# A change to a kernel

A Trainium2 kernel in raw Bass. Each change is traced through the code before it is run; then its result is given, and at the end why.

## The inputs

The reference program's inputs, by name, type and shape:

~~~text
x: float32 [16, 128, 256]
ctx_512: float32 [16, 128, 128]
itok_BxS2xS_0_7: int32 [16, 128, 128]
L0_attn_W_Q: float32 [16, 256, 64]
L0_attn_b_Q: float32 [16, 64]
L0_attn_W_K: float32 [16, 256, 64]
L0_attn_b_K: float32 [16, 64]
L0_attn_W_V: float32 [16, 256, 64]
L0_attn_b_V: float32 [16, 64]
L0_attn_W_O: float32 [16, 64, 256]
L0_attn_b_O: float32 [256]
L0_xattn_proj_in: float32 [8, 512, 256]
L0_xattn_proj_out: float32 [8, 256, 512]
L0_ffn_router_w: float32 [256, 16]
L0_ffn_wg_r: float32 [16, 256, 64]
L0_ffn_wu_r: float32 [16, 256, 64]
L0_ffn_wd_r: float32 [16, 64, 256]
L0_ffn_wg_s: float32 [2, 256, 128]
L0_ffn_wu_s: float32 [2, 256, 128]
L0_ffn_wd_s: float32 [2, 128, 256]
L1_attn_Wqkv: float32 [256, 768]
L1_attn_Wproj: float32 [256, 256]
L1_attn_bproj: float32 [256]
L1_xattn_Wq: float32 [256, 256]
L1_xattn_bq: float32 [256]
L1_xattn_Wk: float32 [128, 256]
L1_xattn_bk: float32 [256]
L1_xattn_Wv: float32 [128, 256]
L1_xattn_bv: float32 [256]
L1_xattn_Wo: float32 [256, 256]
L1_xattn_bo: float32 [256]
L1_ffn_gate_w: float32 [8, 256]
L1_ffn_gate_b: float32 [8]
L1_ffn_rms_w: float32 [8]
L1_ffn_w1: float32 [8, 256, 512]
L1_ffn_b1: float32 [8, 512]
L1_ffn_w2: float32 [8, 512, 256]
L1_ffn_b2: float32 [8, 256]
~~~

## The kernel

This version passes the check below. Parts that the changes do not touch are left out, as marked.

~~~python
import math
import concourse.bass as bass
from concourse import mybir
DT = mybir.dt
F32, F32R, BF16, I32 = DT.float32, DT.float32r, DT.bfloat16, DT.int32
ACT = mybir.ActivationFunctionType
ALU = mybir.AluOpType
AX = mybir.AxisListType
P = 128
B, S, D = 16, 128, 256
DC = D // P
GB = 4
NG = B // GB
GT = GB * S
H = 16
QH = 4
NQ = GB * H // QH
E_OUT, E_HID = 8, 512
HC = E_HID // P
R_N, R_MID, SH_HID = 16, 64, 256
# ... lines 21 to 25 left out
HD = 16
# ... lines 27 to 29 left out
class Region:
    def __init__(self, nc, start, size):
        self.nc, self.start, self.at, self.end = nc, start, start, start + size
    def place(self, name, shape, dt):
        size = 1
        for n in shape[1:]:
            size *= n
        size = (size * (2 if dt == BF16 else 4) + 31) // 32 * 32
        t = self.nc.alloc_sbuf_tensor_at(name, shape, dt, offset=self.at)
        self.at += size
        assert self.at <= self.end, (name, self.at - self.start)
        return t
    def again(self):
        return Region(self.nc, self.start, self.end - self.start)
class Stage:
    pass
def router_products(nc, out, xh, xl, w, n):
    both = [w[:, i, :, :].rearrange("p t n -> p (t n)") for i in range(DC)]
    nc.tensor.matmul(out, xh[0], both[0], start=True, stop=False)
    for i in range(DC):
        nc.tensor.matmul(out[:, 0:n], xl[i], w[:, i, 0, :], start=False, stop=False)
    return nc.tensor.matmul(out, xh[1], both[1], start=False, stop=True)
# ... lines 52 to 57 left out
def program(nc, x_in, ctxT_in, itokT_in, w_a1, w_e1i, w_e1o, w_ffn, w_a4, w_a5, w_e6i, w_e6o,
# ... lines 59 to 63 left out
    KB = 1024
    keep = Region(nc, base, 34 * KB)
    r3 = Region(nc, keep.end, 16 * KB)
    r1 = Region(nc, r3.end, 64 * KB)
    r2 = Region(nc, r1.end, nc.sbuf_usable_end - r1.end - 64)
# ... lines 69 to 76 left out
    gates = keep.place("gates", [P, B, E_OUT], F32)
    bq5 = keep.place("bq5", [P, DC], F32)
    rw = keep.place("rw", [P, DC, 2, R_N], F32R)
    gw = keep.place("gw", [P, DC, 2, E_OUT], F32R)
# ... lines 81 to 93 left out
    ps = nc.alloc_psum_tensor("ps", [P, 8, GT], F32)
    def pair(region, name, shape):
        return region.place(name + "_h", shape, F32R), region.place(name + "_l", shape, F32R)
    wA1 = pair(r1, "wA1", [P, 8 * RAW])
    r1b = r1.again()
    FU = (2 * DC + 2) * FC * P // 8
    wF = pair(r1b, "wF", [P, 8 * FU])
    r1c = r1.again()
    n_Qs = r1c.place("nQs", [P, PAIRS, GB, S], F32R)
    a5_at = r1c.at
    wA5 = pair(r1c, "wA5", [P, 1536])
    slots6 = [pair(r1c, f"w6_{i}", [P, 2 * RAW]) for i in range(2)]
    n_XB = r1c.place("nXB", [P, GB, D], F32)
    n_at = r2.end // 32 * 32 - 32 * KB - 2 * GB * H * ZW * 4
    n_end = Region(nc, n_at, r2.end - n_at)
# ... lines 109 to 111 left out
    wA4 = pair(r3, "wA4", [P, 2048])
# ... lines 113 to 118 left out
    b2rows = r3b.place("b2rows", [P, E_OUT, D], F32)
    b2sum = r3b.place("b2sum", [P, D], F32)
    ebase = r3b.place("ebase", [P, GB, E_OUT], F32)
    lgT = r3b.place("lgT", [P, 2, GT], F32)
# ... lines 123 to 154 left out
    wo4 = Region(nc, r3.start + (2048 + 1536) * 4, 2 * KB).place("wo4", [P, DC * D], F32)
    wo5 = Region(nc, a5_at + (1536 + 1024) * 4, 2 * KB).place("wo5", [P, DC * D], F32)
# ... lines 157 to 160 left out
    GW, WT, NGW, NP = 2, 2 * S, B // 2, 2 * B
    W = Stage()
# ... lines 163 to 170 left out
    W.XT = [pair(m, "wXT0", [P, DC, WT]), None]
    W.V[0] = m.place("wV0", [P, GW, H, 64], F32)
    m2_hidden_at = w_slot(1)
    m.at += 8 * KB
# ... lines 175 to 177 left out
    W.zT = pair(m, "wzT", [P, 8, S])
# ... lines 179 to 183 left out
    W.XT[1] = pair(m, "wXT1", [P, DC, WT])
    a1_raw = raw + [Region(nc, m2_hidden_at + 4 * i * KB, 4 * KB).place(f"a1raw{i + 2}", [P, RAW], F32) for i in range(6)]
    a1_loaded = raw_loaded + [sem(f"a1_loaded{i + 2}") for i in range(6)]
    W.s = signals("w", "g_full xt_hi g_evac bq_ready s_full s_max p_exp rec_done p_ready pt_full pt_ready z_full zt_hi zt_ready "
# ... lines 188 to 193 left out
    def w_of_step(p):
# ... lines 195 to 197 left out
        own, later = [("v", (G, j)) for j in range(4)], G + 1 < NGW
        q, key = ([(kind, (G + 1, j)) for j in range(4)] if later else [] for kind in "qk")
        if not later:
            return ([own[0:1], own[1:2], [], own[2:3]], [own[3:4], [], [], []], [[], [], [], []], [[], [], [], []])[k]
        return ([own[0:1], own[1:2], [("x", (G + 1, 0))], own[2:3]],
                [q[0:1], q[1:2], [], q[2:3]],
                [q[3:4], key[0:1], [], key[1:2]],
                [key[2:3], key[3:4], [], own[3:4]])[k]
# ... lines 206 to 219 left out
    def w_sync(sp):
        s = W.s
        for j in range(NG):
            if j >= 2:
                sp.wait_ge(s["gates_done"], (j - 1) * GB * E_OUT)
            load_ctx(sp, j, ctxg1[:, j % 2, :, :].rearrange("p b s -> p (b s)"), W.ctx_loaded[j % 2])
            sp.dma_start(itokg[:, j % 2, :, :].rearrange("p b s -> p (b s)"),
                         itokT_in[:, j * GT:(j + 1) * GT]).then_inc(W.ctx_loaded[j % 2], 16)
    def load_ctx(sp, g, to, done):
        sp.dma_start(to, ctxT_in[:, bass.ds(g * GT, GT)]).then_inc(done, 16)
    def w_pool(pool):
        s = W.s
        for p in range(NP + 6):
# ... lines 233 to 239 left out
            if 0 <= p - 1 < NP:
                pool.wait_ge(s["rec_done"], p)
                for half in range(2):
                    own = W.Pr[:, (p - 1) % 3, half, :, :]
                    scale = W.rec[:, (p - 1) % 3, half * QH:(half + 1) * QH]
                    nc.gpsimd.tensor_tensor(own, own, scale.unsqueeze(2).broadcast_to([P, QH, S]), ALU.mult).then_inc(s["p_ready"], 1)
# ... lines 246 to 249 left out
    def w_tensor(pe, after):
# ... lines 251 to 263 left out
        def project(G, kind, j):
            w, unit = (w_q, 0) if kind == "q" else (w_k, 2)
            xh, xl = W.XT[G % 2]
# ... lines 267 to 277 left out
        def project_v(G, j):
            b, half = divmod(j, 2)
            xh, xl = W.XT[G % 2]
# ... lines 281 to 373 left out
    def w_scalar(act, after):
        s = W.s
        def x_hi(G):
            F = w_fill(G, "x")
            act.wait_ge(s["g_full"], F + 1)
            nc.scalar.activation(W.XT[G % 2][0][:, :, :].rearrange("p a b -> p (a b)"), ps[:, WG0 + F % 2, :],
                                 ACT.Identity).then_inc(s["xt_hi"], 1)
# ... lines 381 to 388 left out
        def transposed_p(n):
            act.wait_ge(s["pt_full"], n + 1)
            nc.scalar.activation(W.PT[:, n % 2, :, :].rearrange("p a b -> p (a b)"), ps[:, WTB[n % 2], :],
                                 ACT.Identity).then_inc(s["pt_ready"], 1)
        def z_hi(p):
            act.wait_ge(s["z_full"], p + 1)
            nc.scalar.activation(W.zT[0][:, p % 2 * 4:p % 2 * 4 + 4, :].rearrange("p a b -> p (a b)"), ps[:, WZB, :],
                                 ACT.Identity).then_inc(s["zt_hi"], 1)
        x_hi(0)
        for k in A1_BY_ACT:
            act.wait_ge(a1_loaded[k], 16)
            nc.scalar.activation(wA1[0][:, k * RAW:(k + 1) * RAW], a1_raw[k][:, :], ACT.Identity).then_inc(split_act, 1)
# ... lines 401 to 420 left out
    def w_vector(v, link, split_first, extra, c2, after):
        s = W.s
        def fill(kind, i):
# ... lines 424 to 426 left out
            if kind == "x":
                v.wait_ge(s["xt_hi"], G + 1)
                xh, xl = (x[:, :, :].rearrange("p a b -> p (a b)") for x in W.XT[G % 2])
                last = nc.vector.tensor_tensor(xl, bank, xh.bitcast(F32), ALU.subtract)
            else:
# ... lines 432 to 440 left out
                else:
# ... lines 442 to 444 left out
                    last = nc.vector.tensor_tensor(W.V[G % 2][:, b, half * 8:(half + 1) * 8, :],
                                                   bank.rearrange("p (h e) -> p h e", h=8),
                                                   bv1[:, half * GT:(half + 1) * GT].rearrange("p (h e) -> p h e", h=8), ALU.add)
# ... lines 448 to 455 left out
        def z_lo(p):
            v.wait_ge(s["zt_hi"], p + 1)
            own = slice(p % 2 * 4, p % 2 * 4 + 4)
            nc.vector.tensor_tensor(W.zT[1][:, own, :].rearrange("p a b -> p (a b)"), ps[:, WZB, :],
                                    W.zT[0][:, own, :].rearrange("p a b -> p (a b)").bitcast(F32), ALU.subtract).then_inc(s["zt_ready"], 1)
        def gates_of(p, part):
# ... lines 462 to 465 left out
            for e in range(4 * u + 2 * part, 4 * u + 2 * part + 2):
                nc.vector.scalar_tensor_tensor(junk[:, :], itokg[:, j % 2, b % GB, :], float(e), ctxg1[:, j % 2, b % GB, :],
                                               ALU.is_equal, ALU.mult, accum_out=gates[:, b, e:e + 1]).then_inc(s["gates_done"], 1)
                v.wait_ge(s["gates_done"], b * E_OUT + e + 1)
# ... lines 470 to 517 left out
                fill(kind, i)
            for kind, i in w_following(p):
                if kind == "w":
                    split_unit(v, c2.first, i, cut(c2.slot0, i * RAW, RAW), RAW)
                elif kind == "x":
                    mix_transposed_x(v, c2, i)
                else:
                    after["u"](0, i)
        for b in range(B):
            if 2 * b + 5 >= NP + 5:
                norm_a(b)
                norm_b(b)
        v.wait_ge(s["x_done"], B)
    NU = 2 * NG * HC
    NG_STEPS = 13
    def mix_setup(tag, gelu, win, wout, first, pair0, per):
        c = Stage()
# ... lines 535 to 545 stand in the diff
            c.t1 = r3b.place(tag + "t1", [P, B], F32)
            c.t2 = r3b.place(tag + "t2", [P, B], F32)
            c.b1 = r3b.place(tag + "b1", [P, 2, HC], F32)
        else:
            c.slots = [pair(m, f"{tag}w{i}", [P, 2 * RAW]) for i in range(2)]
            c.slot0 = [Region(nc, r1.start + at * KB, 8 * KB).place(f"{tag}w{at}", [P, 2 * RAW], F32R) for at in (8, 40)]
        c.end, c.n = m.at, [0]
        c.s = signals(tag, "g_full xt_hi g_evac u_full hi_ready lo_ready d_full comb_done ln_var rstd_ready x_done "
                           "logits lt_taken lg_back lg_taken ex_ready step b1_ready b2_step half_full")
        return c
    M2 = mix_setup("m2", False, w_e1i, w_e1o, U_E0, U_PAIR, 6)
    M6 = mix_setup("m6", True, w_e6i, w_e6o, U_E6, U_PAIR6, 4)
    def load_unit(sp, base, k, src, ncols):
        sp.wait_ge(prep_done, base + (k - 1))
        sp.dma_start(raw[k % 2][:, 0:ncols], src).then_inc(raw_loaded[k % 2], 16)
    def split_unit(v, base, k, w, ncols, on=nc.vector, quarter=None, whole=None):
        v.wait_ge(raw_loaded[k % 2], (base + (k - k % 2)) * 8 + 16)
# ... lines 563 to 568 left out
        if whole is not None:
# ... lines 570 to 583 left out
    def mix_sync(sp, c):
        with sp.Fori(0, E_OUT // 2) as i:
            base = i * c.per + c.pair0
            odd, even = i * 2 + 1, (i * 2 + 2) % E_OUT
            load_unit(sp, base, 0, c.win[bass.ds(odd, 1)].rearrange("a p n -> (a p) n"), RAW)
            load_unit(sp, base, 1, c.wout[bass.ds(odd, 1)].rearrange("a p n -> (a p) n"), RAW)
            if not c.gelu:
# ... lines 591 to 595 left out
    def mix_order(c):
        start = [] if c.gelu else [("d", 0), ("d", 1)]
        beside = {7: [("b", 1), ("g", (1, 0))], 9: [("g", (1, 1))], 13: [("g", (2, 2))], 17: [("g", (3, 2))]} if c.gelu else {}
        for u in range(M_EARLY, NU):
# ... lines 600 to 602 left out
            if c.gelu and u == 6:
                start.append(("l", NG - 1))
            start.append(("d", u - 2))
            if u == 5:
                start += [("x", 6), ("x", 7)]
            start += beside.get(u, [])
            if u % HC == 2 and u >= HC + 2 and (c.gelu or u != HC + 2):
                start.append(("c", u // HC - 1))
            elif u == 2 * HC and not c.gelu:
                start.append(("c", 0))
        return start
    def mix_x_bank(c, k):
        return 5 if c.gelu and k < M_EARLY_X else 4 + k % 2
    def mix_tensor_parts(pe, c):
        def transposed_x(k):
            g, ch = divmod(k, DC)
            if ch == 0:
                pe.wait_ge(*((N.s["x_done"], (NG + g + 1) * GB) if c.gelu else (W.s["x_done"], (g + 1) * GB)))
            if k < 2 and not c.gelu:
# ... lines 622 to 628 stand in the diff
                pe.wait_ge(c.s["lt_taken"], NG - 1)
            pe.wait_ge(c.s["g_evac"], k + (2 if c.gelu and k < M_EARLY_X else 1))
            for j in range(GB):
# ... lines 632 to 646 stand in the diff
                last = nc.tensor.transpose(ps[:, 5, j * 2 * E_OUT:(j + 1) * 2 * E_OUT],
                                           lgT[0:2 * E_OUT, j // GB, j % GB * S:(j % GB + 1) * S], ident[0:2 * E_OUT, 0:2 * E_OUT])
            last.then_inc(c.s["lg_back"], 1)
        def up(i, u):
            e2, r = divmod(u, NG * HC)
            g, ch = divmod(r, HC)
            first = type(i) is int
            if first and ch == 0 and e2 == 0:
                pe.wait_ge(c.s["g_evac"], (g + 1) * DC + 2)
            if first and u < 2 and not c.gelu:
                pe.wait_ge(W.s["p_exp"], 2 * NP - 1 + u)
            if first and u == 0:
                pe.wait_ge(prep_done, c.first + 1)
            elif r == 0:
                pe.wait_ge(prep_done, i * c.per + (c.pair0 + 2 * e2))
            slot = c.slot0 if first and e2 == 0 else c.slots[e2]
            wh, wl = (t[:, 0:RAW].rearrange("p (k n) -> p k n", k=DC) for t in slot)
# ... lines 664 to 670 stand in the diff
            q, ch = divmod(u, HC)
            if type(i) is int and u == 0:
                pe.wait_ge(prep_done, c.pair0)
            pe.wait_ge(c.s["lo_ready"], i * NU + u + 3)
            if ch == 0:
                pe.wait_ge(c.s["comb_done"], i * (2 * B) + GB * (q + 1))
            slot = c.slot0 if type(i) is int and e2 == 0 else c.slots[e2]
            wh, wl = (t[:, RAW:2 * RAW].rearrange("p (k n) -> p k n", k=HC) for t in slot)
            for j in range(GB):
                acc = ps[:, (2, 6)[q % 2] + j // 2, (j % 2) * D:(j % 2 + 1) * D]
                last = split3(nc, acc, c.hT[0][:, ch, j * S:(j + 1) * S], c.hT[1][:, ch, j * S:(j + 1) * S],
                              wh[:, ch, :], wl[:, ch, :], ch == 0 and j % 2 == 0, ch == HC - 1 and j % 2 == 1,
                              skip_group_check=True)
                if halves and j % 2 == 1:
                    last.then_inc(c.s["half_full"], 1)
            if ch == HC - 1 and not halves:
                last.then_inc(c.s["d_full"], 1)
        return {"x": transposed_x, "l": logits, "b": logits_back, "u": up, "d": down}
    def mix_tensor(pe, c, parts, between=None):
        for kind, k in mix_order(c):
            if kind in "xlb":
                parts[kind](k)
            elif kind in "ud":
                parts[kind](0, k)
        up, down = parts["u"], parts["d"]
        with pe.Fori(1, E_OUT // 2) as i:
            for u in range(NU):
# ... lines 698 to 706 stand in the diff
            e2, ch = u // (NG * HC), u % HC
            if c.gelu and u == 0:
                act.wait_ge(c.s["b1_ready"], i + 1)
            act.wait_ge(c.s["u_full"], i * NU + u + 1)
            if c.gelu:
                bias = c.b1[:, e2, ch:ch + 1]
                nc.scalar.activation(c.h32[:, u % 2, :], ps[:, u % 2, :], ACT.Gelu, bias=bias)
                nc.scalar.activation(c.hT[0][:, ch, :], ps[:, u % 2, :], ACT.Gelu, bias=bias).then_inc(c.s["hi_ready"], 1)
            else:
                nc.scalar.activation(c.hT[0][:, ch, :], ps[:, u % 2, :], ACT.Relu).then_inc(c.s["hi_ready"], 1)
# ... lines 717 to 723 stand in the diff
        for kind, k in mix_order(c):
            if kind == "x":
                parts["x"](k)
            elif kind == "u":
                hidden(0, k)
        with act.Fori(1, E_OUT // 2) as i:
            for u in range(NU):
                hidden(i, u)
    def mix_pool(pool, c):
        if c.gelu:
            gate_root(pool, c, 1)
            pool.wait_ge(c.s["b2_step"], 4)
            pool.wait_ge(c.s["step"], NG_STEPS + 8)
            for g in range(2, NG):
                own = slice(g * GB, (g + 1) * GB)
                nc.gpsimd.tensor_tensor(c.ex[:, own, :], ebase[:, :, :], c.lg[:, own, :], ALU.pow).then_inc(c.s["ex_ready"], 1)
        groups = [slice(g * GB, (g + 1) * GB) for g in range(NG)]
        if c.gelu:
            groups[NG - 1:] = [slice(B - GB, B - 2), slice(B - 2, B)]
        for g, own in enumerate(groups):
            pool.wait_ge(c.s["ln_var"], g + 1)
            nc.gpsimd.tensor_tensor(rstd[:, own], veps[:, own], mhalf[:, own], ALU.pow).then_inc(c.s["rstd_ready"], 1)
    def gate_root(pool, c, half):
        own = slice(half * 8, half * 8 + 8)
        pool.wait_ge(c.s["step"], half * NG_STEPS + 4)
        nc.gpsimd.tensor_tensor(c.t2[:, own], c.t1[:, own], mhalf[:, own], ALU.pow).then_inc(c.s["rstd_ready"], 1)
# ... lines 750 to 757 left out
    def copy_logits(v, c, g):
        v.wait_ge(c.s["logits"], g + 1)
        nc.vector.tensor_copy(lgT[0:2 * E_OUT, g % 2, :], ps[0:2 * E_OUT, 5, :]).then_inc(c.s["lt_taken"], 1)
    def take_logits(v, c, half):
        v.wait_ge(c.s["lg_back"], half + 1)
        nc.vector.reduce_sum(c.ex[:, half * 8:half * 8 + 8, :],
                             ps[:, 5, 0:2 * GB * 2 * E_OUT].rearrange("p (b t e) -> p b e t", b=2 * GB, t=2), AX.X).then_inc(c.s["lg_taken"], 1)
    def gate_scale(v, c, at, part):
# ... lines 766 to 770 left out
        own = slice(at * GB, (at + 1) * GB) if part == 2 and at >= 2 else slice(at * 8, at * 8 + 8)
        lg, ex, t1, t2 = c.lg[:, own, :], c.ex[:, own, :], c.t1[:, own], c.t2[:, own]
        n_own = own.stop - own.start
        def over(t):
            return t.unsqueeze(2).broadcast_to([P, n_own, E_OUT])
        def across(row):
            return row.unsqueeze(1).broadcast_to([P, n_own, row.shape[1]])
        if part == 0:
# ... lines 779 to 783 left out
            step(nc.vector.tensor_scalar(t1, t1, 1.0 / E_OUT, 2.0 ** -23, ALU.mult, ALU.add))
        elif part == 1:
            v.wait_ge(c.s["rstd_ready"], half + 1)
            step(nc.vector.tensor_tensor(lg, lg, over(t2), ALU.mult))
            step(nc.vector.tensor_tensor(lg, lg, across(row_rms), ALU.mult))
            step(nc.vector.reduce_max(t1, lg, AX.X))
            step(nc.vector.tensor_tensor(lg, lg, over(t1), ALU.subtract))
            assert c.n[0] == half * NG_STEPS + 8
        else:
            v.wait_ge(c.s["ex_ready"], at if at >= 2 else 1)
            step(nc.vector.reduce_sum(t1, ex, AX.X))
            step(nc.vector.reciprocal(t2, t1))
            step(nc.vector.tensor_scalar(t1, t2, 1e-6, None, ALU.add))
            step(nc.vector.reciprocal(t1, t1))
            step(nc.vector.tensor_tensor(ng[:, own], t1, t2, ALU.mult))
    def mix_vector_start(v, c):
        v.sem_inc(c.s["g_evac"], 2)
        v.sem_inc(c.s["lo_ready"], 2)
        v.sem_inc(c.s["comb_done"], (1 if c.gelu else 2) * GB)
# ... lines 803 to 809 stand in the diff
            nc.vector.tensor_scalar(c.b1[:, :, :].rearrange("p a b -> p (a b)"), col_b1[:, bass.ds(i * (2 * HC), 2 * HC)],
                                    1.0, None, ALU.mult).then_inc(c.s["b1_ready"], 1)
    def mix_vector_parts(v, c):
        def hidden(i, u):
            ch = u % HC
            v.wait_ge(c.s["hi_ready"], i * NU + u + 1)
            if c.gelu:
                last = nc.vector.tensor_tensor(c.hT[1][:, ch, :], c.h32[:, u % 2, :], c.hT[0][:, ch, :].bitcast(F32), ALU.subtract)
            else:
                last = nc.vector.scalar_tensor_tensor(c.hT[1][:, ch, :], ps[:, u % 2, :], 0.0,
                                                      c.hT[0][:, ch, :].bitcast(F32), ALU.max, ALU.subtract)
            last.then_inc(c.s["lo_ready"], 1)
        def weights(i, u):
            base = i * c.per + c.pair0
            if u in (3, 5):
                k = (u - 3) // 2
                split_unit(v, base, k, cut(c.slots[1], k * RAW, RAW), RAW)
            if u in (8, 12) and not c.gelu:
# ... lines 828 to 833 left out
    def mix_vector(v, c, parts, beside=None, between=None):
# ... lines 835 to 843 left out
        def combine(i, q):
            e2, g = divmod(q, NG)
            if c.gelu and type(i) is int and i == 0 and e2 == 1:
                add_biases(g)
            v.wait_ge(c.s["d_full"], i * (2 * NG) + q + 1)
            for j in range(GB):
                t = g * GB + j
                gate = ng[:, t:t + 1] if c.gelu else gates[:, t, bass.ds(i * 2 + e2, 1)]
                acc = ps[:, (2, 6)[q % 2] + j // 2, (j % 2) * D:(j % 2 + 1) * D]
                nc.vector.scalar_tensor_tensor(X[:, t, :], acc, gate, X[:, t, :], ALU.mult, ALU.add).then_inc(c.s["comb_done"], 1)
        def stats_of(g):
            seqs = range(g * GB, (g + 1) * GB)
            v.wait_ge(c.s["comb_done"], (E_OUT - 1) * B + (g + 1) * GB + 2 * GB)
            for t in seqs:
                n[0] += 1
                nc.vector.bn_stats(stats[:, t, :], X[:, t, :]).then_inc(c.s["step"], 1)
            v.wait_ge(c.s["step"], n[0])
            for t in seqs:
                n[0] += 1
                nc.vector.bn_aggr(mv[:, t, :], stats[:, t, :]).then_inc(c.s["step"], 1)
            v.wait_ge(c.s["step"], n[0])
            own = slice(g * GB, (g + 1) * GB)
            nc.vector.tensor_scalar(veps[:, own].unsqueeze(2), mv[:, own, 1:2], LN_EPS, None, ALU.add).then_inc(c.s["ln_var"], 1)
        def normalise(g):
            v.wait_ge(c.s["rstd_ready"], g + (3 if c.gelu else 1))
            for t in range(g * GB, (g + 1) * GB):
                nc.vector.tensor_scalar(X[:, t, :], X[:, t, :], mv[:, t, 0:1], rstd[:, t:t + 1],
                                        ALU.subtract, ALU.mult).then_inc(c.s["x_done"], 1)
        for kind, k in mix_order(c):
# ... lines 873 to 883 left out
            elif kind == "c":
                combine(0, k)
        if c.gelu:
            add_biases(NG - 1)
        if beside:
            beside()
        with v.Fori(1, E_OUT // 2 - 1) as i:
            mix_biases(c, i)
            for u in range(NU):
                hidden(i, u)
                if u % HC == 2:
                    combine(i, u // HC - 1)
                weights(i, u)
        i = E_OUT // 2 - 1
        mix_biases(c, i)
        for u in range(NU):
            hidden(i, u)
            q = u // HC - 1
            if u % HC == 2:
                combine(i, q)
                if q >= NG:
                    stats_of(q - NG)
# ... lines 906 to 920 stand in the diff
            v.wait_ge(c.s["half_full"], h + 1)
            for j, t in enumerate(of_half(h)):
                nc.vector.scalar_tensor_tensor(X[:, t, :], ps[:, 6 + h, j * D:(j + 1) * D], ng[:, t:t + 1], X[:, t, :],
                                               ALU.mult, ALU.add).then_inc(c.s["comb_done"], 1)
        def stats_half(h):
            v.wait_ge(c.s["comb_done"], E_OUT * B - GB + 2 * (h + 1) + 2 * GB)
            for t in of_half(h):
                n[0] += 1
                nc.vector.bn_stats(stats[:, t, :], X[:, t, :]).then_inc(c.s["step"], 1)
            v.wait_ge(c.s["step"], n[0])
            for t in of_half(h):
                n[0] += 1
                nc.vector.bn_aggr(mv[:, t, :], stats[:, t, :]).then_inc(c.s["step"], 1)
            v.wait_ge(c.s["step"], n[0])
            own = slice(of_half(h).start, of_half(h).stop)
            nc.vector.tensor_scalar(veps[:, own].unsqueeze(2), mv[:, own, 1:2], LN_EPS, None, ALU.add).then_inc(c.s["ln_var"], 1)
        def normalise_half(h):
# ... lines 938 to 950 left out
    F3.XT = pair(m, "f3XT", [P, DC, GT])
    F3.gs = m.place("f3gs", [P, 2, GT], F32)
    F3.tt = m.place("f3tt", [P, 2, GT], F32)
    F3.h32 = m.place("f3h32", [P, 2, GT], F32)
    F3.combT = m.place("f3combT", [P, GT], F32R)
# ... lines 956 to 962 left out
    F3.hT = pair(m, "f3hT", [P, 3, GT])
    F3.r = m.place("f3r", [P, GB, D], F32)
    m2 = Region(nc, M2.end, r2.end - M2.end)
    F3.sel32 = m2.place("f3sel32", [P, FC - SC, P], F32)
    F3.sel = r1b.place("f3sel", [P, FC - SC, P], F32R)
    F3.s = signals("f3", "xs_loaded xt_hi g_full g_evac soft_exp comb_ready gu_full sg_ready t_done hi_ready h_ready "
# ... lines 969 to 1010 left out
    def ffn_last(g):
        return type(g) is int and g == NG - 1
# ... lines 1013 to 1016 left out
    def ffn_sync(sp):
        s = F3.s
        with sp.Fori(1, NG) as g:
            sp.wait_ge(s["xt_hi"], g * DC + C1)
# ... lines 1021 to 1038 left out
    def ffn_tensor_x(pe):
# ... lines 1040 to 1043 left out
        def transposed_x(g, ch):
            src = X if type(g) is int and g in (-1, NG - 1) else F3.Xs
            if src is F3.Xs:
# ... lines 1047 to 1056 left out
    def ffn_tensor(pe, first_keys, first_queries):
# ... lines 1058 to 1061 left out
        def up(g, c):
            pe.wait_ge(s["sg_ready"], g * FC + c + 1)
            pe.wait_ge(s["t_done"], g * FC + c + 1)
            for part in range(2):
                at = (part * FC + c) * P
                for k in range(DC):
                    last = split3(nc, ps[:, 2 * part + c % 2, :], wgu[0][:, k, at:at + P], wgu[1][:, k, at:at + P],
                                  F3.XT[0][:, k, :], F3.XT[1][:, k, :], k == 0, k == DC - 1)
# ... lines 1070 to 1077 left out
        def down(g, c):
            pe.wait_ge(s["h_ready"], g * FC + c + 1 + C1)
            if c == 0:
                pe.wait_ge(s["r_done"], g * GB + C1)
            for j in range(GB):
                acc = ps[:, 6 + j // 2, (j % 2) * D:(j % 2 + 1) * D]
                last = split3(nc, acc, F3.hT[0][:, c % 3, j * S:(j + 1) * S], F3.hT[1][:, c % 3, j * S:(j + 1) * S],
                              wd[0][:, c, :], wd[1][:, c, :], c == 0 and j % 2 == 0, c == FC - 1 and j % 2 == 1,
                              skip_group_check=True)
            if c == FC - 1:
                last.then_inc(s["d_full"], 1)
        def logits(g):
            bank = g_fill(g, FL)
            pe.wait_ge(s["g_evac"], ffn_evac(g, -1))
            for j in range(GB):
                xh, xl = ([x[:, i, j * S:(j + 1) * S] for i in range(DC)] for x in F3.XT)
# ... lines 1094 to 1101 left out
        def steps(g, order):
            for kind, c in order:
                if kind == "x":
                    transposed_x(g, c)
                elif kind == "l":
                    logits(g)
# ... lines 1108 to 1113 left out
                elif kind == "d":
                    down(g, c)
# ... lines 1116 to 1121 left out
    def ffn_scalar(act):
        s = F3.s
        act.sem_inc(s["sg_ready"], 2)
        act.sem_inc(s["xt_hi"], C1)
        def transposed_x(g, ch):
            act.wait_ge(s["g_full"], ffn_full(g, ffn_x(g, ch)))
            to = N.XT0 if ffn_last(g) else F3.XT
            nc.scalar.activation(to[0][:, ch, :], ps[:, 4 + ch % 2, :], ACT.Identity).then_inc(s["xt_hi"], 1)
        def steps(g, order):
            for kind, c in order:
# ... lines 1132 to 1139 left out
                elif kind == "h":
# ... lines 1141 to 1144 left out
                    nc.scalar.activation(F3.hT[0][:, c % 3, :], F3.h32[:, c % 2, :], ACT.Identity).then_inc(s["hi_ready"], 1)
                elif kind in ("nk evac", "nq evac"):
                    n_hi_qk(act, 0, kind[1], c)
        for ch in range(DC):
# ... lines 1149 to 1153 left out
    def ffn_transposed_x(v, g, ch):
        s = F3.s
        v.wait_ge(s["xt_hi"], (g + 1) * DC + ch + 1 + C1)
        to = N.XT0 if ffn_last(g) else F3.XT
# ... lines 1158 to 1161 left out
        v.sem_inc(s["g_evac"], 2)
# ... lines 1163 to 1172 left out
    def ffn_vector(v, link, of_mixture, following):
# ... lines 1174 to 1176 left out
        def logits(g):
# ... lines 1178 to 1181 left out
            nc.vector.tensor_tensor(F3.lg[:, :, :], F3.comb[:, :, :], over(F3.t1[:, :], R_N), ALU.subtract).then_inc(s["g_evac"], 1)
# ... lines 1183 to 1207 left out
                nc.vector.tensor_tensor(F3.h32[:, c % 2, :], F3.tt[:, c % 2, :], ps[:, 4 + c % 2, :], ALU.mult).then_inc(s["g_evac"], 1)
# ... lines 1209 to 1214 left out
            nc.vector.tensor_tensor(lo, src, hi.bitcast(F32), ALU.subtract).then_inc(s["g_evac"], 1)
# ... lines 1216 to 1234 left out
            nc.vector.tensor_scalar(veps[:, 0:GB].unsqueeze(2), mv[:, 0:GB, 1:2], LN_EPS, None, ALU.add).then_inc(s["ln_var"], 1)
        def norm(g):
            v.wait_ge(s["rstd_ready"], g + 1)
            for j in range(GB):
                nc.vector.tensor_scalar(X[:, g * GB + j, :], sums_of(g)[:, j, :], mv[:, j, 0:1], rstd[:, j:j + 1],
                                        ALU.subtract, ALU.mult).then_inc(s["x_done"], 1)
            v.wait_ge(s["x_done"], (g + 1) * GB)
        def steps(g, order):
            if type(g) is not int:
                link.begin(g, 1, F_LINKS)
            for kind, c in order:
                if kind == "x":
                    ffn_transposed_x(v, g, c)
                    if ffn_last(g) and c == DC - 1:
                        following()
                elif kind in ("nk evac", "nq evac"):
# ... lines 1251 to 1266 stand in the diff
                        n, at = (768, k * 768) if k < 2 else (256, 1536 + (k - 2) * 256)
                        split_unit(v, U_A4, k, cut(wA4, at, n), n, quarter=(D, k + 1) if k < 2 else None, whole=None if k < 2 else wo4[:, (k - 2) * D:(k - 1) * D])
                elif kind == "c":
                    gates_transposed(g)
                elif kind == "h":
                    v.wait_ge(s["hi_ready"], g * FC + c + 1)
                    nc.vector.tensor_tensor(F3.hT[1][:, c % 3, :], F3.h32[:, c % 2, :], F3.hT[0][:, c % 3, :].bitcast(F32),
                                            ALU.subtract).then_inc(s["h_ready"], 1)
                elif kind == "m":
                    norm_stats(g - 1)
                elif kind == "n":
                    norm(g - 1)
            if type(g) is not int:
                link.end(NG - 1)
        ffn_groups(v, steps)
        def last_residual(j):
# ... lines 1283 to 1289 left out
    NGG = 2 * NG
    NQUADS, NSEQS = NGG * NQ, NGG * GB
# ... lines 1292 to 1294 left out
    N = Stage()
    m = r2.again()
    nQc_h = m.place("nQc_h", [P, DC, GT], F32R)
    N.XT = F3.XT
    m.at += 2 * DC * GT * 4
    N.Qc = nQc_h, m.place("nQc_l", [P, DC, GT], F32R)
    N.Kc = pair(m, "nKc", [P, DC, GT])
    N.CT = pair(m, "nCT", [P, GT])
    N.ctxg = m.place("nctxg", [P, GT], F32)
    m.at = r2.start + 32 * KB
    N.r = m.place("nr", [P, 2, D], F32)
    N.z = m.place("nz", [P, 2, D], F32)
    N.zT = m.place("nzT", [P, 2, DC, S], F32)
    N.rec = m.place("nrec", [P, H], F32)
    N.zr = m.place("nzr", [P, 4, S], F32)
    N.PT = m.place("nPT", [P, 2, QH, S], F32)
    N.XT0 = pair(Region(nc, m.at, 8 * KB), "nXT0", [P, DC, GT])
    N.Kc0 = pair(Region(nc, keep.start + B * D * 4, 8 * KB), "nKc0", [P, DC, GT])
    f_last = Region(nc, r1.start + 8 * FU * 4, 4 * KB).place("f3last", [P, GB, D], F32)
    N.Pr = m.place("nPr", [P, 4, QH, S], F32)
    assert m.at <= n_at
    N.V, N.Km, N.Qs, N.XB = n_V, n_Km, n_Qs, n_XB
    N.s = signals("n", "g_full g_evac xt_hi qk_hi ct_hi ct_ready ctx_loaded s_full s_max p_ready pt_full pt_even pt_odd z_full "
                       "z_zeroed zr_ready zb_full rec_done z_ready zt_full zt_ready eps_added o_full r_done xb_ready ln_var rstd_ready x_done")
    N.q_laid = [sem(f"n_q_laid{j}") for j in range(2)]
    N.k_laid = [sem(f"n_k_laid{j}") for j in range(2)]
# ... lines 1321 to 1338 left out
    def n_seq(kind, n, lag):
        return [(kind, (n - lag) // 4)] if (n - lag) % 4 == 0 and 0 <= (n - lag) // 4 < NSEQS else []
    N_STEPS = NQUADS + 17
    def n_order():
        order = list(n_fills(0).values())
        for n in range(N_STEPS):
            order += n_quad("s", n) + n_seq("zt", n, 9) + n_quad("t", n, 2) + n_quad("pv", n, 3)
            order += n_seq("zb", n, 7) + n_seq("o", n, 10) + n_fill_of(n) + n_following(n)
        return order
    def n_order_scalar():
        order = list(n_fills(0).values())
        for n in range(N_STEPS):
            order += n_quad("t", n, 2) + n_quad("s", n)
            order += ([("me", 0)] if n == NQUADS - NQ + M_E_AT else []) + (n_following(n, 1) if n >= NQUADS else [])
            order += n_seq("ze", n, 5) + n_seq("zt", n, 8) + n_fill_of(n) + (n_following(n, 1) if n < NQUADS else [])
        return order
    def n_order_vector():
        order = list(n_fills(0).values())
        for n in range(N_STEPS):
            later = n_following(n - 1, 1)
            shared = [f for f in later if f[0] in ("mx", "ml")]
            order += n_quad("s", n) + shared + n_seq("zn", n, 8) + n_quad("t", n, 2)
            order += n_seq("nb", n, 16) + n_seq("ns", n, 14) + n_seq("na", n, 11)
            order += n_fill_of(n - 1) + [f for f in later if f not in shared] + ([("fs", 0)] if n == 2 else []) + ([("fn", 0)] if n == 4 else [])
        return order
    def n_order_pool():
        order = []
        for n in range(N_STEPS):
# ... lines 1367 to 1379 stand in the diff
    def n_taken(f):
        kind, i = f
        if kind == "zb":
            return N.s["z_ready"], i + 1
        return N.s["g_evac"], n_filled(i[0], {"x": 0, "k": NK, "q": NQF, "v": NV}[kind] + i[1])
    def n_x(G):
        return N.XT0 if G == 0 else N.XT
    def n_keys(G):
        return N.Kc0 if G == 0 else N.Kc
    def n_sync(sp, beside):
        s = N.s
        def lay(to, j, own, c, x, done):
            seqs, tok = slice(2 * j, 2 * j + 2), slice(2 * j * S, (2 * j + 2) * S)
            sp.dma_start(to[own, :, seqs, :].rearrange("e p b s -> e p (b s)").bitcast(F32),
                         c[:, x, tok].bitcast(F32)).then_inc(done[j], 16)
        def lay_keys(G, j, *only):
            for x in only or range(2):
                for t in range(3):
                    own = slice(HD * (3 * x + t), HD * (3 * x + t + 1))
                    lay(N.Km[:, :, x, :, :], j, own, n_keys(G)[t // 2], x, N.k_laid)
        def lay_queries(j, *only):
            for x in only or range(2):
                for t in range(3):
                    own = slice(HD * (3 * x + t), HD * (3 * x + t + 1))
                    lay(N.Qs[:, :, :, :], j, own, N.Qc[t % 2], x, N.q_laid)
# ... lines 1405 to 1433 left out
    def n_pool(pool, beside):
# ... lines 1435 to 1457 left out
        for kind, i in n_order_pool():
# ... lines 1459 to 1465 left out
            elif kind == "na" and i % GB == GB - 1 and i + 1 < NSEQS:
# ... lines 1467 to 1475 left out
    def n_projections(pe):
        s = N.s
        def g_fill(*f):
            F = n_place[f]
            if F >= 2:
                pe.wait_ge(*n_taken(n_ring[F - 2]))
# ... lines 1482 to 1503 left out
    def n_tensor(pe, after, projections):
# ... lines 1505 to 1525 left out
        def scores(n):
# ... lines 1527 to 1535 left out
            if c.mask is not None:
                nc.tensor.matmul(bank, identb[:, :], c.mask[:, :, :].rearrange("p a b -> p (a b)"), start=True, stop=False)
            for i in range(2):
                p = 2 * q + i
                last = nc.tensor.matmul(bank[:, i * 2 * S:(i + 1) * 2 * S], N.Qs[0:ROWS, p, b, :],
                                        N.Km[0:ROWS, p, :, b, :],
                                        start=c.mask is None, stop=c.mask is None or i == 1)
# ... lines 1543 to 1565 left out
        def back_z(B):
            pe.wait_ge(s["zr_ready"], B + 1)
            if ("zb", B) in n_place:
                bank = g_fill("zb", B)
            else:
                pe.wait_ge(s["g_evac"], n_filled(NGG - 1, NF - 1))
                pe.wait_ge(s["z_ready"], B)
                bank = n_bank(("zb", B))
# ... lines 1574 to 1576 left out
        def transpose_z(B):
            pe.wait_ge(s["z_ready"], B + 1)
# ... lines 1579 to 1592 left out
        for kind, i in n_order():
# ... lines 1594 to 1613 left out
            elif kind == "zb":
# ... lines 1615 to 1629 left out
    def n_hi(act, kind, i, out, signal, **bias):
        act.wait_ge(N.s["g_full"], n_filled(i[0], {"x": 0, "k": NK, "q": NQF}[kind] + i[1]))
        nc.scalar.activation(out, n_bank((kind, i)), ACT.Identity, **bias).then_inc(signal, 1)
    def n_hi_qk(act, G, kind, ch):
# ... lines 1634 to 1639 left out
        bias = {} if b_col is None else {"bias": b_col[:, ch:ch + 1]}
        to = (n_keys(G) if kind == "k" else N.Qc)[0]
        n_hi(act, kind, (G, ch), to[:, ch, :], N.s["qk_hi"], **bias)
    def n_scalar(act, after):
        s = N.s
        def transposed_p(n):
            act.wait_ge(s["pt_full"], n + 1)
            nc.scalar.activation(N.PT[:, n % 2, :, :].rearrange("p a b -> p (a b)"), ps[:, TB[n % 2], :],
                                 ACT.Identity).then_inc(s["pt_odd"], 1)
        for kind, i in n_order_scalar():
            if kind == "me":
                act.wait_ge(M6.s["step"], 8)
                nc.scalar.activation(M6.ex[:, 0:8, :], M6.lg[:, 0:8, :], ACT.Exp, scale=2.0).then_inc(M6.s["ex_ready"], 1)
            elif kind == "x":
                if i[0] > 0:
                    n_hi(act, kind, i, N.XT[0][:, i[1], :], s["xt_hi"])
            elif kind in ("k", "q"):
                if i[0] > 0:
                    n_hi_qk(act, i[0], kind, i[1])
            elif kind == "t":
                if i % 2:
                    transposed_p(i)
            elif kind == "s":
                act.wait_ge(s["s_max"], i + 1)
                for j in range(QH):
                    last = nc.scalar.activation(N.Pr[:, i % 4, j, :], ps[:, SB[i % 2], j * S:(j + 1) * S], ACT.Exp,
# ... lines 1666 to 1672 stand in the diff
                        act.wait_ge(N.q_laid[j], NGG * LAID)
                        act.sem_inc(waited_act, 1)
                after["x"](i)
            elif kind == "mu":
                after["u"](0, i)
            elif kind == "ze":
                act.wait_ge(s["z_full"], i + 1)
                if i > 0:
                    act.wait_ge(s["zb_full"], i)
                nc.scalar.activation(N.zr[:, :, :].rearrange("p a b -> p (a b)"), ps[:, ZB5, :],
                                     ACT.Identity).then_inc(s["zr_ready"], 1)
            elif kind == "zt":
                act.wait_ge(s["zt_full"], i + 1)
                nc.scalar.activation(N.zT[:, i % 2, :, :].rearrange("p a b -> p (a b)"), ps[:, EB, 0:D],
                                     ACT.Identity).then_inc(s["zt_ready"], 1)
    def n_lo_x(v, G, ch):
        s = N.s
        v.wait_ge(s["xt_hi"], G * DC + ch + 1)
        nc.vector.tensor_tensor(N.XT[1][:, ch, :], n_bank(("x", (G, ch))), N.XT[0][:, ch, :].bitcast(F32),
                                ALU.subtract).then_inc(s["g_evac"], 1)
    def n_lo_qk(v, G, kind, ch):
# ... lines 1694 to 1699 left out
        if b_col is None:
# ... lines 1701 to 1705 left out
    def n_vector(v, link, of_ffn, c6, after):
        s = N.s
        def value(G, b):
# ... lines 1709 to 1712 left out
            if c.bv is None:
# ... lines 1714 to 1717 left out
        def normalised(B):
            zz = n_bank(("zb", B)).rearrange("p (h e) -> p h e", h=H)
# ... lines 1720 to 1722 left out
            nc.vector.tensor_tensor(N.z[:, B % 2, :].rearrange("p (h e) -> p h e", h=H), zz[:, :, 0:HD],
                                    N.rec[:, :].unsqueeze(2).broadcast_to([P, H, HD]), ALU.mult).then_inc(s["z_ready"], 1)
# ... lines 1725 to 1802 left out
    with block as block:
        @block.sync
        def _(sp):
            def load_x(g):
                own = slice(g * GB, (g + 1) * GB)
                sp.dma_start(X[:, own, :], x_in[own].rearrange("b s d -> s b d")).then_inc(x_loaded[g], 16)
# ... lines 1809 to 1850 left out
            for own in [slice(g * GB, (g + 1) * GB) for g in range(NG - 1)] + [slice(B - GB, B - 2), slice(B - 2, B)]:
                sp.wait_ge(M6.s["x_done"], own.stop)
                sp.dma_start(out[own].rearrange("b s d -> s b d"), X[:, own, :]).then_inc(out_stored, 16)
# ... lines 1854 to 1910 left out
        def _(v):
            link = Link(v)
            def constants():
                nc.vector.tensor_scalar(bq5[:, :], col_bq5, 1 / 4.0, None, ALU.mult).then_inc(consts_dve, 1)
                both = ((rw, col_rw[:, 0:DC * R_N].rearrange("p (k n) -> p k n", k=DC)),
                        (gw, col_rw[:, DC * R_N:].rearrange("p (k n) -> p k n", k=DC)))
                for w, col in both:
                    nc.vector.tensor_copy(w[:, :, 0, :], col).then_inc(consts_dve, 1)
                v.wait_ge(consts_dve, 5)
                for w, col in both:
# ... lines 1921 to 1953 left out
            of_mixture = mix_vector(v, M2, m2, lambda: (ffn_selector(v), ffn_vector_start(v)), lambda ch: ffn_vector_begin(v, ch))
            def start_n():
                v.wait_ge(F3.s["g_evac"], ffn_evac(NG - 1, ffn_x(NG - 1, DC - 1)))
                for name in ("g_full", "xt_hi", "g_evac"):
                    v.sem_inc(N.s[name], DC)
            of_ffn = ffn_vector(v, link, of_mixture, start_n)
# ... lines 1960 to 1966 left out
def kernel(**inputs):
# ... lines 1968 to 1992 left out
    down = [a[f"L0_ffn_wd_{n}"].reshape(-1, 256) for n in "sr"]
    x["w_ffn"] = np.concatenate([chunked(np.concatenate(gu, 1)), chunked(np.concatenate(down, 0))], 1)
# ... lines 1995 to 2018 left out
~~~

## The check

Each version is built for the chip and then run in the instruction-level simulator with its race detector on. The run must end, and the outputs must be finite and agree with the reference within bounds. A version can fail by a data race, a semaphore race, a deadlock, NaN or inf, wrong values, a read of memory that it has not written, or a refusal by the build. The simulator fills memory that was never written with NaN and refuses most reads of bytes that still belong to an earlier tile. The race detector takes semaphore waits and drains, with what follows from them, as order. Queue order serves between TensorE's matmuls and transposes, except in the row-tile case below; on another engine it does not order a compute instruction's write after an earlier compute instruction's read, whatever the distance. It also counts as data races, when nothing orders them, two engines on one PSUM bank and 32-partition quadrant, reads included; two matmuls from different row tiles of one tiling mode into one bank and quadrant; and two Pool instructions in which different Q7 cores both read or both write the same 16 partitions, the cores being counted from each operand's start partition. A wait on an engine's compute instruction covers its earlier compute instructions. Most reads of SBUF or PSUM bytes last written under another tensor's name are refused, padding included.

## Change 1, to the kernel above

~~~diff
--- before.py
+++ after.py
@@ -535,11 +535,14 @@
         c.gelu, c.win, c.wout = gelu, win, wout
         c.first, c.pair0, c.per = first, pair0, per
         m = r2.again()
-        c.XT = pair(m, tag + "XT", [P, NG, DC, GT])
+        own = pair(m, tag + "XT", [P, NG, DC, GT])
+        c.XT = [[x[:, g, :, :] for g in range(NG)] for x in own]
         m.at = n_km_at if gelu else m2_hidden_at
         c.hT = pair(m, tag + "hT", [P, HC, GT])
         if gelu:
             c.slots, c.slot0 = slots6, slots6[0]
+            for x, x0 in zip(c.XT, pair(Region(nc, a5_at, 8 * KB), tag + "XT0", [P, DC, GT])):
+                x[0] = x0[:, :, :]
             c.h32 = m.place(tag + "h32", [P, 2, GT], F32)
             c.lg = r3b.place(tag + "lg", [P, B, E_OUT], F32)
             c.ex = r3b.place(tag + "ex", [P, B, E_OUT], F32)
@@ -622,7 +625,7 @@
                 pe.wait_ge(W.s["g_evac"], w_fill(NGW - 1, "v", 2 + k) + 1)
             if c.gelu and k == 0:
                 pe.wait_ge(N.s["g_evac"], n_filled(NGG - 1, NF - 1))
-                pe.wait_ge(N.s["z_ready"], NSEQS - GB)
+                pe.wait_ge(N.s["z_ready"], NSEQS - GB - 1)
             if c.gelu and k == 4:
                 pe.wait_ge(c.s["lg_taken"], 1)
             elif c.gelu and k == 7:
@@ -632,15 +635,15 @@
                 last = nc.tensor.transpose(ps[:, mix_x_bank(c, k), j * S:(j + 1) * S], X[:, g * GB + j, ch * P:(ch + 1) * P], ident[:, :])
             last.then_inc(c.s["g_full"], 1)
         def logits(g):
-            pe.wait_ge(c.s["g_evac"], max(g + 1, 2) * DC + 2)
+            pe.wait_ge(c.s["g_evac"], (g + 1) * DC + 2)
             if g == 1:
                 pe.wait_ge(c.s["lt_taken"], 1)
             both = [gw[:, i, :, :].rearrange("p t e -> p (t e)") for i in range(DC)]
             rows_hl, rows_h = ps[0:2 * E_OUT, 5, :], ps[0:E_OUT, 5, :]
-            nc.tensor.matmul(rows_hl, both[0], c.XT[0][:, g, 0, :], start=True, stop=False)
+            nc.tensor.matmul(rows_hl, both[0], c.XT[0][g][:, 0, :], start=True, stop=False)
             for i in range(DC):
-                nc.tensor.matmul(rows_h, gw[:, i, 0, :], c.XT[1][:, g, i, :], start=False, stop=False)
-            nc.tensor.matmul(rows_hl, both[1], c.XT[0][:, g, 1, :], start=False, stop=True).then_inc(c.s["logits"], 1)
+                nc.tensor.matmul(rows_h, gw[:, i, 0, :], c.XT[1][g][:, i, :], start=False, stop=False)
+            nc.tensor.matmul(rows_hl, both[1], c.XT[0][g][:, 1, :], start=False, stop=True).then_inc(c.s["logits"], 1)
         def logits_back(half):
             pe.wait_ge(c.s["lt_taken"], 2 * half + 2)
             for j in range(2 * GB):
@@ -664,7 +667,7 @@
             pe.wait_ge(c.s["lo_ready"], i * NU + u + 1)
             for k in range(DC):
                 last = split3(nc, ps[:, u % 2, :], wh[:, k, ch * P:(ch + 1) * P], wl[:, k, ch * P:(ch + 1) * P],
-                              c.XT[0][:, g, k, :], c.XT[1][:, g, k, :], k == 0, k == DC - 1)
+                              c.XT[0][g][:, k, :], c.XT[1][g][:, k, :], k == 0, k == DC - 1)
             last.then_inc(c.s["u_full"], 1)
         def down(i, u, halves=False):
             e2 = u // (NG * HC) % 2
@@ -698,9 +701,9 @@
                 up(i, u)
                 down(i, u - 2)
         i = E_OUT // 2
-        down(i, -2)
         if between:
             between()
+        down(i, -2)
         down(i, -1, halves=c.gelu)
     def mix_scalar_parts(act, c):
         def hidden(i, u):
@@ -717,7 +720,7 @@
         def transposed_x(k):
             g, ch = divmod(k, DC)
             act.wait_ge(c.s["g_full"], k + 1)
-            nc.scalar.activation(c.XT[0][:, g, ch, :], ps[:, mix_x_bank(c, k), :], ACT.Identity).then_inc(c.s["xt_hi"], 1)
+            nc.scalar.activation(c.XT[0][g][:, ch, :], ps[:, mix_x_bank(c, k), :], ACT.Identity).then_inc(c.s["xt_hi"], 1)
         return {"x": transposed_x, "u": hidden}
     def mix_scalar(act, c, parts):
         hidden = parts["u"]
@@ -803,7 +806,7 @@
     def mix_transposed_x(v, c, k):
         g, ch = divmod(k, DC)
         v.wait_ge(c.s["xt_hi"], k + 1)
-        nc.vector.tensor_tensor(c.XT[1][:, g, ch, :], ps[:, mix_x_bank(c, k), :], c.XT[0][:, g, ch, :].bitcast(F32),
+        nc.vector.tensor_tensor(c.XT[1][g][:, ch, :], ps[:, mix_x_bank(c, k), :], c.XT[0][g][:, ch, :].bitcast(F32),
                                 ALU.subtract).then_inc(c.s["g_evac"], 1)
     def mix_biases(c, i):
         if c.gelu:
@@ -906,15 +909,18 @@
             if u % HC == 3 and q >= NG:
                 if between and u == NU - 1:
                     between(0)
-                normalise(q - NG)
+                    between(1)
+                else:
+                    normalise(q - NG)
             weights(i, u)
         if not c.gelu:
-            between(1)
-            combine(i, 2 * NG - 1)
+            def last_combine():
+                normalise(NG - 2)
+                combine(E_OUT // 2 - 1, 2 * NG - 1)
             def last_norm():
                 normalise(NG - 1)
                 v.wait_ge(c.s["x_done"], B)
-            return lambda: stats_of(NG - 1), last_norm
+            return last_combine, lambda: stats_of(NG - 1), last_norm
         def of_half(h):
             return range(B - GB + 2 * h, B - GB + 2 * h + 2)
         def combine_half(h):
@@ -1251,16 +1257,18 @@
                     n_lo_qk(v, 0, kind[1], c)
                 elif kind == "l":
                     logits(g)
+                    if type(g) is int and g == 0:
+                        of_mixture[0]()
                 elif kind == "a":
                     residual(g - 1)
                 elif kind == "r":
                     router(g)
                     if type(g) is int and g == 0:
-                        of_mixture[0]()
+                        of_mixture[1]()
                 elif kind == "t":
                     product(g, c)
                     if type(g) is int and g == 0 and c == 1:
-                        of_mixture[1]()
+                        of_mixture[2]()
                         v.sem_inc(stage_done, 1)
                     if type(g) is int and g == 0 and 4 <= c < 8:
                         k = c - 4
@@ -1367,13 +1375,13 @@
             order += n_quad("s", n) + n_seq("na", n, 11) + n_seq("ns", n, 14)
             order += [("mg", 0)] if n == NQUADS - NQ + M_G_AT[0] + 1 else []
         return order
-    M_X_AT, M_L_AT, M_U_AT, M_D_AT = (6, 7, 8, 9, 14, 15), (10, 11, 16), (16, 17, 18, 19), (20, 21)
-    M_B_AT, M_G_AT, M_E_AT = (12,), (12, 13, 17), 16
+    M_X_AT, M_L_AT, M_U_AT, M_D_AT = (2, 4, 7, 9, 15, 16), (6, 11, 17), (16, 17, 18, 19), (20, 21)
+    M_B_AT, M_G_AT, M_E_AT = (13,), (13, 14, 17), 17
     def n_following(n, later=0):
         k = n - (NQUADS - NQ)
         order = [("m" + kind, at.index(k)) for kind, at in (("b", M_B_AT), ("x", M_X_AT), ("l", M_L_AT), ("d", M_D_AT), ("g", M_G_AT)) if k in at]
         return order + ([("mu", M_U_AT.index(k - later))] if k - later in M_U_AT else [])
-    n_ring = [f for f in n_order() if f[0] in ("x", "k", "q", "v") or f[0] == "zb" and f[1] < NSEQS - GB]
+    n_ring = [f for f in n_order() if f[0] in ("x", "k", "q", "v") or f[0] == "zb" and f[1] < NSEQS - GB - 1]
     n_place = {f: F for F, f in enumerate(n_ring)}
     def n_bank(f):
         return ps[:, G0 + (n_place[f] % 2 if f in n_place else 0), :]
@@ -1666,7 +1674,7 @@
                                                 bias=negm[:, i % 4, j:j + 1])
                 last.then_inc(s["p_ready"], 1)
             elif kind == "mx":
-                if i == 0:
+                if i == DC:
                     for j in range(2):
                         act.wait_ge(N.k_laid[j], NGG * LAID)
                         act.sem_inc(waited_act, 1)
~~~

### Trace

1. Hunks in order.
 - mix_setup: `c.XT` becomes a list of per-group views; for M6, group 0 moves to a new 8 KiB pair at `a5_at`.
 - transposed_x: the k == 0 wait on `z_ready` drops by one.
 - logits: the `g_evac` target for g = 0 drops from 6 to 4; views are re-indexed.
 - up, ACT and DVE transposes: re-indexing only.
 - mix_tensor: `between()` now precedes `down(i, -2)`.
 - mix_vector: M2's last normalise and combine move into `of_mixture[0]`, called after the FFN logits of group 0.
 - Tables: `M_X_AT`, `M_L_AT`, `M_B_AT`, `M_G_AT`, `M_E_AT` move; `n_ring` loses the zb of sequence NSEQS-5.
 - n_scalar: the laid waits move from mx 0 to mx DC = 2.

2. New pair at `a5_at`. Each half is [P, 2, 512] F32R, 2·512·4 = 4096 bytes, so bytes 0 to 8 KiB from `a5_at`. `wA5` takes 2·6 KiB = 12 KiB there. `wo5` begins at (1536+1024)·4 = 10240 bytes, beyond the pair. Could ACT overwrite projection weights still in use? The PE waits `pe.wait_ge(N.s["g_evac"], n_filled(NGG - 1, NF - 1))` before mx 0, so every last-group fill has been evacuated and its matmuls are done. ACT writes only after `c.s["g_full"]`, which follows. All chunks are written, hi by ACT and lo by DVE, before logits or up read them under the new name.

3. Moved laid waits. The old array for group g has hi at r2 + 4g KiB and lo at r2 + 16 + 4g KiB. Group 0 covered `nQc_h` and `Kc` hi, which lay DMAs read; it no longer lies there. Group 1 is first written at k = 2: hi over `N.XT` hi (4 to 8 KiB), lo over `Kc` lo (20 to 24 KiB). ACT waits at `if i == DC:` before writing, and DVE's lo follows through `xt_hi`. The moved wait sits where it is needed.

4. The zb ring. NQ = 16; call base = NQUADS-16. zb with lag 7 puts NSEQS-6 at base-1, NSEQS-5 at base+3 and NSEQS-4 at base+7. The new mx 0 is at base+2 and needs `z_ready` of NSEQS-5, i.e. normalisation of sequence NSEQS-6, at DVE step base (lag 8). zb NSEQS-5 now takes bank G0 after waiting `z_ready` ≥ B, as the else branch does. The early transposes use bank 5 by `mix_x_bank`. With G0 = 4, as the two-bank ring beside bank 5 suggests, they are disjoint. Whether the last group's fills finish by base+1, which mx 0 at base+2 needs, depends on `n_fill_of`, which is left out.

5. M2's tail. `between()` before `down(i, -2)` changes only PE order; downs write banks 2, 3 or 6, 7 and the FFN transposes write 4 + ch % 2. Does a DVE wait now precede its producer? `last_combine` waits `d_full`, issued by the PE's downs directly after `between()`. The FFN group 0 transposes need an early group of X. No cycle shows in the printed lines, though `ffn_tensor_x` is largely left out.

6. Bank 5 in the new M6 order. Old order by step: x0 6, x1 7, x2 8, x3 9, l0 10, l1 11, b0 12, x4 14, x5 15, l2 16. New: x0 2, x1 4, l0 6, x2 7, x3 9, l1 11, b0 13, x4 15, x5 16, l2 17. So a transpose into bank 5 now follows logits 0 directly. `logits` writes `rows_hl, rows_h = ps[0:2 * E_OUT, 5, :], ...`, and DVE reads it by `nc.vector.tensor_copy(lgT[0:2 * E_OUT, g % 2, :], ps[0:2 * E_OUT, 5, :])`, raising `lt_taken`.

7. Is x2 in bank 5? `return 5 if c.gelu and k < M_EARLY_X else 4 + k % 2`. The constant's line is left out, but `start += [("x", 6), ("x", 7)]` leaves six early transposes, matching six entries of `M_X_AT`, and x4's wait on `lg_taken` guards bank 5. Then k = 2 uses bank 5.

8. What does the PE wait for before x2? The body of transposed_x is fully visible between excerpt and hunk. k = 2 is even, so it waits `N.s["x_done"]` for group 1; the k == 0, 4 and 7 branches do not apply; then `g_evac` ≥ k + 2 = 4. The initial credit is 2, x0 and x1 add 2: 4 is already reached, and logits 0 itself waited for the same `(g + 1) * DC + 2` = 4. Copying logits does not raise `g_evac`. So nothing here names `lt_taken`. Only logits 1 has `if g == 1: pe.wait_ge(c.s["lt_taken"], 1)`, four steps too late.

9. Could `x_done` close it? It counts the normalised sequences of attentions 4 and 5: (NG + 2)·GB is reached with attention 5's second group of four. These are produced by DVE's "nb" at lag 16; the sequence concerned, NSEQS-9, gives 4·(NSEQS-9)+16 = NQUADS-20 = base-4. That is well before l0.

10. Could other PE waits in step base+7 close it? DVE handles following work one step later: `later = n_following(n - 1, 1)`, so copy l0 is at DVE step base+7, after the maximum of quad base+7. On the PE that step holds s(base+7), t(base+5), pv(base+4), zb(NSEQS-4), then x2. pv(base+4) can depend on DVE's even transposed copy at step base+6. zb(NSEQS-4) needs `z_ready` NSEQS-4, at DVE step base+4, and `zr_ready`, from ACT step base+5. t(base+5) needs probabilities of quad base+5. Each producer precedes DVE step base+7's copy in DVE order, so completing it proves nothing about the copy. Some wait lines in scores and pv are left out, but their data dependencies reach no later than this.

11. Consequence. The x2 transposes write all of bank 5, 128 partitions, while DVE may still read partitions 0 to 15. The Trainium skill's PSUM page says two engines on one bank and quadrant at once raise a collision, with no arbitration. Values would also be overwritten. x3 at base+9 and logits 1 follow behind the same hole.

12. Remaining table moves: x4 waits `lg_taken` 1 after b0 at 13, l2 at 17 follows x4 and x5 and needs `g_evac` 8 = 2 + 6. `mg` and `me` wait on `step` counts; no fault appears in the printed waits.

13. Weighing. The unseen fill schedule could hide a deadlock, but only as a possibility. The missing order between copy_logits(0) and transpose x2 on bank 5 stands in visible lines and is schedule-independent for the detector. The forecast is a data race on PSUM bank 5.

Verdict before the run: it fails with a data race (chance of passing: 8 in 100).

### Result

The version failed with a data race.

~~~text
PsumBankConflict: PSUM bank conflict (core 0): DVE READ(ps) and the earlier PE WRITE(ps) both use PSUM bank 5, partitions 0-31, and nothing orders them: the earlier instruction is PE instruction #7512 and engine DVE is only synchronized with PE instructions through #7496.
Prior Instruction I-8913 :  PE Matmult out=[dt.float32@ps_set+2944:[[4096, 128], [1, 128]]] in=[dt.float32@ident_52_set:[[128, 128], [1, 128]], dt.float32@X_49_set+1792:[[4096, 128], [1, 128]]] start_tensor_calc=True stop_tensor_calc=True is_transpose=True tile_size=(128, 128) tile_position=(0, 0)  update:S[m6_g_full]++1
Current Instruction I-16146 : DVE TensorCopy wait:S[m6_logits]>=1 out=[dt.float32@lgT_93_set:[[1024, 16], [1, 512]]] in=[dt.float32@ps_set+2560:[[4096, 16], [1, 512]]]  update:S[m6_lt_taken]++1
~~~

## Trying a fix

Step 8 found it. Output `ps_set+2944` is bank 5 at j = 3, and source `X_49_set+1792` is sequence 7, chunk 0, so PE #7512 is x2. The DVE copy awaits only `m6_logits`, and the DVE is synchronized with PE instructions only through #7496. Before x2 the PE must await `lt_taken` 1.

~~~diff
--- before.py
+++ after.py
@@ -627,4 +627,6 @@
                 pe.wait_ge(N.s["g_evac"], n_filled(NGG - 1, NF - 1))
                 pe.wait_ge(N.s["z_ready"], NSEQS - GB - 1)
+            if c.gelu and k == 2:
+                pe.wait_ge(c.s["lt_taken"], 1)
             if c.gelu and k == 4:
                 pe.wait_ge(c.s["lg_taken"], 1)
~~~

The wait puts x2, and x3 behind it, after copy 0. Logits 1 awaits x3's evacuation, b0 awaits copy 1, and x4 awaits `lg_taken`. The copy needs logits 0 and follows the DVE's quad base+7, whose scores the PE issues before x2, so no cycle appears. The reported pair lies beyond the earlier x0 waits. Later overlaps, such as group 1's new place in time, could still hide a second fault behind left-out lines. Chance of passing: 86 in 100.

The patched version passed the check.

The pass confirms that this wait was all the check missed, and it bears out step 8. It does not confirm each table move by itself, and the patched version was not run on a chip. The patch cures the fault: x2 and the copy of logits 0 use one bank, and they no longer overlap. Every table move stays. Logits 1's own wait for the same count is now redundant but harmless. The printed `mix_order` shows no second place to mend.

## Why change 1 failed

The check's rule decides the case: two engines on one PSUM bank and quadrant need an order from semaphore waits or drains, and a wait that can be met before the copy has finished gives none. In the passing kernel no `x` transpose stood between l0 at 10 and b0 at 12. There l1 waited `lt_taken` 1, b0 waited `lt_taken` 2 and x4 waited `lg_taken` 1.

The Trainium skill's PSUM page also says that two engines on one bank and quadrant at once collide and are not arbitrated. A chip would be exposed to a collision or to overwritten logits (not run).

The trace in hindsight. Step 8 decided it, and it holds.

Step 11 is false in "x3 at base+9 and logits 1 follow behind the same hole". x3 waits `g_evac` ≥ 5. Only the DVE's subtraction for x2 brings the count to 2 + 3 = 5, and that comes at DVE step base+8, after the copy at base+7. Logits 1 waits `lt_taken` 1 itself. Only x2 was exposed.

Step 10 is loose in "Each producer precedes DVE step base+7's copy in DVE order": `zr_ready` and `p_ready` are raised by ACT, so they have no place in DVE order. Its conclusion holds, because the message shows the copy unordered against x2. Step 1 is loose too: the normalise that moves into `of_mixture[0]` is `normalise(NG - 2)`, the last but one; `normalise(NG - 1)` was already in `last_norm`.

Step 7 inferred `M_EARLY_X`, whose line is left out, from other printed lines; the message confirms bank 5 for k = 2. Step 4 guessed G0 = 4 and left the last fills open, and step 5 rested partly on the left-out `ffn_tensor_x`. The patched version passed, which settles the deadlock doubts for the simulator.

To carry over. When a schedule table moves a transpose between a matmul and the copy of its result in the same PSUM bank, check that the transpose has a wait that can be met only after this copy. The copy's own semaphore serves, and so does a count that a later compute instruction of the copying engine must raise, as for x3. An evacuation count that can be reached without the copy does not order the transpose after it.
